# A change to a kernel

A Trainium2 kernel in raw Bass. Each change is traced through the code before it is run; then its result is given, and at the end why.

## The inputs

The reference program's inputs, by name, type and shape:

~~~text
x: float32 [32, 256, 128]
adj: float32 [32, 256, 256]
L0_gnn_w_se: float32 [3, 128]
L0_gnn_b_se: float32 [3]
L0_gnn_conv1_w: float32 [128, 128, 1]
L0_gnn_bn1_g: float32 [128]
L0_gnn_bn1_b: float32 [128]
L0_gnn_bn1_m: float32 [128]
L0_gnn_bn1_v: float32 [128]
L0_gnn_conv2_w: float32 [128, 128, 17]
L0_gnn_bn2_g: float32 [128]
L0_gnn_bn2_b: float32 [128]
L0_gnn_bn2_m: float32 [128]
L0_gnn_bn2_v: float32 [128]
L0_gnn_w_msg: float32 [128, 128]
L0_gnn_b_msg: float32 [128]
L0_gnn_w_ih: float32 [384, 256]
L0_gnn_b_ih: float32 [384]
L0_gnn_w_hh: float32 [384, 128]
L0_gnn_b_hh: float32 [384]
L0_ffn_gate_w: float32 [128, 16]
L0_ffn_gate_b: float32 [16]
L0_ffn_w1: float32 [16, 128, 256]
L0_ffn_w2: float32 [16, 128, 256]
L0_ffn_w3: float32 [16, 256, 128]
L1_gnn_W_t: float32 [128, 128]
L1_gnn_b_t: float32 [128]
L1_gnn_W_h: float32 [128, 128]
L1_gnn_theta: float32 [128, 128]
L1_ffn_gate_w: float32 [128, 8]
L1_ffn_gate_b: float32 [8]
L1_ffn_w1: float32 [8, 128, 512]
L1_ffn_b1: float32 [8, 512]
L1_ffn_w2: float32 [8, 512, 128]
L1_ffn_b2: float32 [8, 128]
L2_gnn_W_rel: float32 [128, 128]
L2_gnn_b_rel: float32 [128]
L2_gnn_W_root: float32 [128, 128]
L2_gnn_ln_gamma: float32 [128]
L2_gnn_ln_beta: float32 [128]
L2_ffn_W_fx: float32 [512, 128]
L2_ffn_b_fx: float32 [512]
L2_ffn_W_x: float32 [512, 128]
L2_ffn_b_x: float32 [512]
L2_ffn_W_slice: float32 [64, 64]
L2_ffn_b_slice: float32 [64]
L2_ffn_temperature: float32 [1, 8, 1, 1]
L2_ffn_hy_in_w: float32 [1168, 512]
L2_ffn_hy_conv_w: float32 [640, 3]
L2_ffn_hy_conv_b: float32 [640]
L2_ffn_hy_dt_bias: float32 [8]
L2_ffn_hy_A_log: float32 [8]
L2_ffn_hy_D: float32 [8]
L2_ffn_hy_fcD_w: float32 [8, 512]
L2_ffn_hy_norm_w: float32 [512]
L2_ffn_hy_out_w: float32 [512, 512]
L2_ffn_out_w: float32 [128, 512]
L2_ffn_out_b: float32 [128]
L3_gnn_Wq: float32 [128, 128]
L3_gnn_Wk: float32 [128, 128]
L3_gnn_Wv: float32 [128, 128]
L3_gnn_Wo: float32 [128, 128]
L3_gnn_bo: float32 [128]
L3_ffn_ln1_w: float32 [128]
L3_ffn_ln2_w: float32 [128]
L3_ffn_wq: float32 [128, 128]
L3_ffn_wk: float32 [64, 128]
L3_ffn_wv: float32 [64, 128]
L3_ffn_wo: float32 [128, 128]
L3_ffn_router_w: float32 [8, 128]
L3_ffn_w1: float32 [8, 341, 128]
L3_ffn_w2: float32 [8, 128, 341]
L3_ffn_w3: float32 [8, 341, 128]
~~~

## The kernel

This version passes the check below. Parts that the changes do not touch are left out, as marked.

~~~python
from contextlib import ExitStack
import numpy as np
import concourse.bass as bass
from concourse import mybir
F32 = mybir.dt.float32
F32R = mybir.dt.float32r
I32 = mybir.dt.int32
U32 = mybir.dt.uint32
ALU = mybir.AluOpType
ACT = mybir.ActivationFunctionType
AX = mybir.AxisListType
ds = bass.ds
P = 128
D = 128
GRAPHS, NODES = 32, 256
TILES = GRAPHS * NODES // P
TURN = 512
TT = TURN // P
TURNS = GRAPHS * NODES // TURN
# ... lines 20 to 29 left out
def then(eng, ins, sem, value):
    ins.then_inc(sem, 1)
    eng.wait_ge(sem, value)
# ... lines 33 to 36 left out
        for name, (rows, cols) in fields.items():
# ... lines 38 to 40 left out
        c, rows, cols = self.at[name]
# ... lines 42 to 44 left out
        for name, (c, rows, cols) in self.at.items():
            out[0:rows, c:c + cols] = np.reshape(arrays[name], (rows, cols))
        return out
LAYOUT = {}
# ... lines 49 to 81 left out
    for _ in range(4):
# ... lines 83 to 89 left out
        ins = v.tensor_scalar(h[:, k, :], c.src[:, t, :], c.rstd[:, ds(t, 1)], c.shift[:, ds(t, 1)],
                              ALU.mult, ALU.add)
    return ins
def finish_rows(v, c, turn, store=True):
# ... lines 94 to 105 left out
def hold(v, c, cell=1):
    v.tensor_copy(c.tick[:, cell:cell + 1], c.tick[:, 0:1])
# ... lines 108 to 110 left out
def wait_past(eng, sem, value):
    if not isinstance(value, int) or value > 0:
        eng.wait_ge(sem, value)
# ... lines 114 to 123 left out
        def sb(name, shape):
            return ctx.enter_context(nc.sbuf_tensor("g0_" + name, shape, F32))
        def sem(name):
            return c.sem("g0_" + name)
        h = sb("h", [P, TT, D])
        hT = [sb(f"hT{i}", [P, TURN]) for i in range(2)]
# ... lines 130 to 145 left out
        B = c.bank
# ... lines 147 to 153 left out
        dist_ps, exp_ready, A_ready = sem("dist_ps"), sem("exp_ready"), sem("A_ready")
# ... lines 155 to 159 left out
        outT_ready, out_ps, x_done = sem("outT_ready"), sem("out_ps"), sem("x_done")
# ... lines 161 to 296 left out
                def to_features(t):
                    pe.wait_ge(h_ready, t + 1)
                    for k in range(TT):
                        ins = pe.transpose(B[0][:, k * P:(k + 1) * P], h[:, k, :], c.ident[:])
                    ins.then_inc(hT_ps, 1)
# ... lines 302 to 392 left out
        def sb(n, shape, dt=F32):
            return ctx.enter_context(nc.sbuf_tensor(f"{name}_{n}", shape, dt))
# ... lines 395 to 407 left out
    E, B = m.count, c.bank
    with ExitStack() as ctx:
        def sb(n, shape, dt=F32):
            return ctx.enter_context(nc.sbuf_tensor(f"{name}_r_{n}", shape, dt))
        def sem(n):
            return c.sem(f"{name}_r_{n}")
        h = [sb(f"h{i}", [P, TT, D]) for i in range(2)]
        hT = [sb(f"hT{i}", [P, TURN]) for i in range(2)]
# ... lines 416 to 428 left out
                def front(t, par):
                    wait_past(v, hT_ps, t - 1)
                    wait_past(v, stored[par], 8 * (t - par))
                    normalise(v, c, t, h[par]).then_inc(h_ready, 1)
# ... lines 433 to 447 left out
                def turn(t, par, first, last):
                    a.wait_ge(hT_ps, t + 1)
                    wait_past(a, logits_ps, t - 1)
                    if "ln2" in w:
                        a.activation(hT[par][:], B[par][:], ACT.Copy, scale=w["ln2"]).then_inc(hT_ready, 1)
                    else:
                        a.activation(hT[par][:], B[par][:], ACT.Copy).then_inc(hT_ready, 1)
# ... lines 455 to 457 left out
                def to_features(t, par):
                    pe.wait_ge(h_ready, t + 1)
                    wait_past(pe, hT_ready, t - 1)
                    for k in range(TT):
                        ins = pe.transpose(B[par][:, k * P:(k + 1) * P], h[par][:, k, :], c.ident[:])
                    ins.then_inc(hT_ps, 1)
# ... lines 464 to 474 left out
def moe_slots(nc, c, name, m, w, r):
    E, B = m.count, c.bank
    N = TILES * E
    halves = [(i * 512, min(512, N - i * 512)) for i in range(-(-N // 512))]
    with ExitStack() as ctx:
        def sb(n, shape, dt=F32):
            return ctx.enter_context(nc.sbuf_tensor(f"{name}_s_{n}", shape, dt))
        def sem(n):
            return c.sem(f"{name}_s_{n}")
# ... lines 484 to 496 left out
        step, filled, upto_ready, shifted, exp_ready, chosen_ready, rank_ps = (
# ... lines 498 to 504 left out
        with nc.Block() as block:
# ... lines 506 to 526 left out
            def _(v):
# ... lines 528 to 563 left out
                now, far = 0, 1
                while far < TILES:
                    v.tensor_copy(scan[1 - now][:, 0:far, :], scan[now][:, 0:far, :])
                    done(v.tensor_tensor(scan[1 - now][:, far:, :], scan[now][:, far:, :], scan[now][:, 0:TILES - far, :], ALU.add))
                    now, far = 1 - now, far * 2
# ... lines 569 to 574 left out
                at, far = 0, 1
                while far < E:
                    v.tensor_copy(ends[1 - at][:, 0:far], ends[at][:, 0:far])
                    done(v.tensor_tensor(ends[1 - at][:, far:], ends[at][:, far:], ends[at][:, 0:E - far], ALU.add))
                    at, far = 1 - at, far * 2
# ... lines 580 to 606 left out
def moe_inverse(nc, c, name, m, w, r):
    B = c.bank
    STEPS = TT * m.top
    with ExitStack() as ctx:
        def sb(n, shape, dt=F32):
            return ctx.enter_context(nc.sbuf_tensor(f"{name}_i_{n}", shape, dt))
        def sem(n):
            return c.sem(f"{name}_i_{n}")
# ... lines 615 to 624 left out
                def turn(t, par, first, last):
                    wait_past(v, used_ps, t - 1)
                    for i in range(STEPS):
                        at, k = ds(t * TT + i % TT, 1), i // TT
                        v.tensor_scalar(lanes[par][:, i, :], w["lane_no"], r.lane[k][:, at], None, ALU.is_equal)
                        ins = v.tensor_scalar(tiles[par][:, i, :], w["tile_no"], r.tile[k][:, at], pair1[k][:, at],
                                              ALU.is_equal, ALU.mult)
                    ins.then_inc(hot_ready, 1)
# ... lines 633 to 643 left out
                def turn(t, par, first, last):
                    pe.wait_ge(hot_ready, t + 1)
                    for i in range(STEPS):
                        ins = pe.matmul(B[0][:, 0:m.tiles], lanes[par][:, i, :], tiles[par][:, i, :],
                                        start=(first and i == 0), stop=(last and i == STEPS - 1))
                    ins.then_inc(used_ps, 1)
                every_turn(pe, turn)
def moe_experts(nc, c, name, m, w, r):
    E, NCH, B = m.count, m.chunks, c.bank
    Q = 4
    QUADS = m.tiles // Q
    split = m.width > 512
    w1 = w["w1"].rearrange("p (e h) -> p e h", e=E)
    w3 = w["w3"].rearrange("p (e c d) -> p e c d", e=E, c=NCH)
    LAG_T, LAG_Y = 2, 3
    with ExitStack() as ctx:
        def sb(n, shape, dt=F32):
            return ctx.enter_context(nc.sbuf_tensor(f"{name}_e_{n}", shape, dt))
        def sem(n):
            return c.sem(f"{name}_e_{n}")
# ... lines 664 to 689 left out
        with nc.Block() as block:
            @block.gpsimd
            def _(g):
# ... lines 693 to 711 left out
                def quad(q, par, first, last):
# ... lines 713 to 721 left out
            def _(v):
# ... lines 723 to 746 left out
                def quad(q, par, first, last):
# ... lines 748 to 766 left out
            def _(a):
# ... lines 768 to 780 left out
                def quad(q, par, first, last):
# ... lines 782 to 796 left out
            def _(pe):
                def to_features(q, par):
                    pe.wait_ge(gathered[par], 8 * Q * (q - par) + 16 * Q)
                    wait_past(pe, xT_ready, q)
                    for k in range(Q):
                        ins = pe.transpose(B[0][:, k * P:(k + 1) * P], rows_in[par][:, k, :], c.ident[:])
                    ins.then_inc(xT_ps, 1)
# ... lines 804 to 835 left out
                def quad(q, par, first, last):
# ... lines 837 to 852 left out
def moe_combine(nc, c, name, m, w, r):
    with ExitStack() as ctx:
        def sb(n, shape, dt=F32):
            return ctx.enter_context(nc.sbuf_tensor(f"{name}_c_{n}", shape, dt))
        def sem(n):
            return c.sem(f"{name}_c_{n}")
# ... lines 859 to 864 left out
        with nc.Block() as block:
# ... lines 866 to 873 left out
            def _(v):
                def turn(t, par, first, last):
                    rows_ = ds(t * TT, TT)
# ... lines 877 to 898 left out
                def turn(t, par, first, last):
                    a.wait_ge(loaded[par], 8 * m.top * (t - par) + 16 * m.top)
                    for k in range(TT):
                        ins = a.activation(y[par][0][:, k, :], y[par][0][:, k, :], ACT.Copy, scale=r.gate[0][:, ds(t * TT + k, 1)])
                    ins.then_inc(weighted, 1)
                every_turn(a, turn)
LAYOUT["gnn1"] = Layout(theta=(P, D), w_t=(P, D), w_h=(P, D), b_t=(P, D))
def phase_gnn1(nc, c):
# ... lines 907 to 909 left out
    B = c.bank
    with ExitStack() as ctx:
        def sb(n, shape, dt=F32):
            return ctx.enter_context(nc.sbuf_tensor(f"g1_{n}", shape, dt))
        def sem(n):
            return c.sem(f"g1_{n}")
        h = sb("h", [P, TT, D])
        hT = [sb(f"hT{i}", [P, TURN]) for i in range(2)]
# ... lines 918 to 932 left out
        scaled, mixed, neg_ready, exp_ready = sem("scaled"), sem("mixed"), sem("neg_ready"), sem("exp_ready")
        elu_ready, x_sum = sem("elu_ready"), sem("x_sum")
        with nc.Block() as block:
# ... lines 936 to 947 left out
                def turn(t, par, first, last):
                    if not last:
                        degree_norm(t + 1, 1 - par)
                every_turn(g, turn)
            @block.vector
            def _(v):
                v.memset(one[:], 1.0).then_inc(one_ready, 1)
                def front(t, par):
# ... lines 956 to 1016 left out
            def _(pe):
                mm = pe.matmul
                def to_features(t):
                    pe.wait_ge(h_ready, t + 1)
                    wait_past(pe, hT_ready, t)
                    for k in range(TT):
                        ins = pe.transpose(B[0][:, k * P:(k + 1) * P], h[:, k, :], c.ident[:])
                    ins.then_inc(hT_ps, 1)
                def front(t, par):
# ... lines 1026 to 1056 left out
def phase_gnn2(nc, c):
# ... lines 1058 to 1060 left out
    B = c.bank
    def wide(ap):
        return ap[:, None, :].broadcast_to([P, TT, D])
    with ExitStack() as ctx:
        def sb(n, shape, dt=F32):
            return ctx.enter_context(nc.sbuf_tensor(f"g2_{n}", shape, dt))
        def sem(n):
            return c.sem(f"g2_{n}")
# ... lines 1069 to 1071 left out
        hT = [sb(f"hT{i}", [P, TURN]) for i in range(2)]
# ... lines 1073 to 1080 left out
        conv_ps, tail, x_sum = sem("conv_ps"), sem("tail"), sem("x_sum")
        with nc.Block() as block:
# ... lines 1083 to 1089 left out
            def _(g):
                def front(t, par):
                    g.wait_ge(ve2_ready, t + 1)
                    g.tensor_tensor(rstd2[:], ve2[:], c.minus_half[:, 0:TT], ALU.pow).then_inc(rstd2_ready, 1)
                    g.wait_ge(hn_ready, t + 1)
                    then(g, g.tensor_tensor(hg[:], hn[:], wide(w["gamma"]), ALU.mult), hg_ready, t + 1)
                    wait_past(g, conv_ps, t - 1)
                    g.tensor_tensor(h[par][:], hg[:], wide(w["beta"]), ALU.add).then_inc(h_ready, 1)
                front(0, 0)
                def turn(t, par, first, last):
                    if not last:
                        front(t + 1, 1 - par)
                every_turn(g, turn)
            @block.vector
            def _(v):
                def front(t, par):
# ... lines 1106 to 1134 left out
                def turn(t, par, first, last):
                    a.wait_ge(hT_ps, t + 1)
                    a.activation(hT[par][:], B[0][:], ACT.Copy).then_inc(hT_ready, 1)
                    a.wait_ge(agg_ps, t + 1)
                    a.activation(aggT[:], B[1][:], ACT.Copy).then_inc(agg_ready, 1)
# ... lines 1140 to 1166 left out
KC = IN2 // P
# ... lines 1168 to 1174 left out
def phase_ffn2(nc, c):
# ... lines 1176 to 1185 left out
    B = c.bank
    LG = (B[3], B[2])
    def heads(ap):
# ... lines 1189 to 1191 left out
    with ExitStack() as ctx:
        def sb(n, shape, dt=F32):
            return ctx.enter_context(nc.sbuf_tensor(f"f2_{n}", shape, dt))
        def sem(n):
            return c.sem(f"f2_{n}")
        h, hT, xmT = sb("h", [P, TT, D]), sb("hT", [P, TURN]), sb("xmT", [P, KC, TURN])
# ... lines 1198 to 1233 left out
        with nc.Block() as block:
# ... lines 1235 to 1250 left out
            def _(v):
# ... lines 1252 to 1268 left out
                def soft_a(t, k):
                    n = (t * TT + k) * 2
                    v.wait_ge(lg_ps, t * TT + k + 1)
                    bank, lg = LG[k % 2][:], heads(LG[k % 2][:])
# ... lines 1273 to 1282 left out
                def pooled(t, g):
# ... lines 1284 to 1286 left out
                    for a in range(2):
                        rows_ = slice(a * HD2, (a + 1) * HD2)
# ... lines 1289 to 1292 left out
                    for a in range(2):
                        rows_ = slice(a * HD2, (a + 1) * HD2)
# ... lines 1295 to 1301 left out
                def convolve(t, pad, weights, bias, out, k_range, done, n):
                    for tap in range(TAPS2 - 1, -1, -1):
                        for k in k_range:
                            src = pad[:, k, :, tap:tap + SL]
# ... lines 1306 to 1405 left out
            def _(a):
# ... lines 1407 to 1427 left out
                def tail_o(t):
                    a.wait_ge(ot_ps, t + 1)
                    for hh in range(2):
                        rows_ = slice(hh * HD2, (hh + 1) * HD2)
# ... lines 1432 to 1438 left out
                def turn(t, par, first, last):
# ... lines 1440 to 1445 left out
                    a.activation(xpad[:, :, :, TAPS2 - 1:], B[5][:].rearrange("p (k a s) -> p k a s", k=KC, a=2), ACT.Copy).then_inc(xpad_ready, 1)
                    a.wait_ge(bcd_ps, t + 1)
                    a.activation(bcpad[:, :, :, TAPS2 - 1:], B[6][0:NS2, 0:2 * P].rearrange("p (k a s) -> p k a s", k=2, a=2), ACT.Copy)
                    a.activation(dtr[:], B[6][:, 2 * P:2 * P + 2 * HEADS2], ACT.Copy).then_inc(bcd_ready, 1)
# ... lines 1450 to 1466 left out
                    a.activation(xtok[:], B[5][:], ACT.Copy).then_inc(xtok_ready, 1)
# ... lines 1468 to 1486 left out
                    a.activation(tx[:], yg[:], ACT.Square, accum_out=ms[:]).then_inc(ms_ready, 1)
# ... lines 1488 to 1495 left out
            def _(pe):
                mm = pe.matmul
                def to_features(t):
                    pe.wait_ge(h_ready, t + 1)
                    wait_past(pe, swT_ready, t * TT - TT)
                    for k in range(TT):
                        ins = pe.transpose(B[0][:, k * P:(k + 1) * P], h[:, k, :], c.ident[:])
                    ins.then_inc(hT_ps, 1)
                def fx_piece(t, k):
                    pe.wait_ge(hT_ready, t + 1)
                    wait_past(pe, fx_ready, t * TT + k)
                    mm(B[1][:], hT[:, k * P:(k + 1) * P], w["w_fx"], start=True, stop=True).then_inc(fx_ps, 1)
                def xm_piece(t, j):
                    wait_past(pe, xm_ready, t * KC + j)
                    mm(B[2][:], w["w_x"][:, j * P:(j + 1) * P], hT[:], start=True, stop=True).then_inc(xm_ps, 1)
# ... lines 1511 to 1547 left out
                def tail_fin(t):
# ... lines 1549 to 1553 left out
                    ins.then_inc(fin_ps, 1)
# ... lines 1555 to 1561 left out
                def turn(t, par, first, last):
                    more = not last
                    pe.wait_ge(fx_ready, t * TT + TT)
                    wait_past(pe, x_sum, t - 1)
# ... lines 1566 to 1653 left out
                        lg_piece(t + 1, 3)
                    swT_piece(t, par, 3, None)
                every_turn(pe, turn)
                tail_y(TURNS - 1, None)
                tail_o(TURNS - 1, None)
# ... lines 1659 to 1667 stand in the diff
    w = {n: L.view(W, n) for n in L.at}
    B = c.bank
# ... lines 1670 to 1693 stand in the diff
        def sem(n):
# ... lines 1695 to 1726 stand in the diff
                do(t, u - lag)
            elif not first:
                do(t - 1, u - lag + U)
        with nc.Block() as block:
            @block.sync
            def _(sp):
                if not causal:
                    def load(t, par, first, last):
                        if not first:
                            wait_past(sp, low_ready, (t - 1) * U)
# ... lines 1737 to 1739 left out
            def _(g):
                def front(t, par):
                    if causal:
                        g.wait_ge(ve2_ready, t + 1)
                        g.tensor_tensor(rs2[:], ve2[:], c.minus_half[:, 0:TT], ALU.pow).then_inc(rs2_ready, 1)
                    else:
                        g.wait_ge(log_ready, t + 1)
                        g.tensor_tensor(nla[par][:], nla[par][:], minus1[:, 0:1, None].broadcast_to([P, 4, NODES]),
                                        ALU.mult).then_inc(nla_ready, 1)
                if not causal:
                    g.memset(minus1[:], -1.0).then_inc(minus1_ready, 1)
                    g.wait_ge(minus1_ready, 1)
                front(0, 0)
                def turn(t, par, first, last):
                    if not last:
                        front(t + 1, 1 - par)
                every_turn(g, turn)
            @block.vector
            def _(v):
                if not causal:
                    v.memset(tiny[:], 1e-6)
                    v.memset(vv[0][:, :, :, HD_G:], 0.0)
                    v.memset(vv[1][:, :, :, HD_G:], 0.0).then_inc(fill, 1)
                def front_n(t, par):
# ... lines 1764 to 1778 left out
                    then(v, ins, rms, t * 3 + 3)
                    mean_square(v, ve2, mv2, rms2, t, ve2_ready)
                def front_h(t, par):
                    v.wait_ge(rs2_ready, t + 1)
                    wait_past(v, hT_ps, t)
# ... lines 1784 to 1808 stand in the diff
                        other = w["far"][:, c0:c0 + keys] if causal else nla[par][:, 2 * g + qt, :]
# ... lines 1810 to 1828 stand in the diff
                    rows_ = ds(t * TT, TT)
                    if causal:
                        then(v, v.tensor_tensor(c.xs[:], tiles4(FIN[:]), c.X1[:, rows_, :], ALU.add), x_sum, t + 1)
                        v.tensor_tensor(c.X[:, rows_, :], c.X[:, rows_, :], c.xs[:], ALU.add)
                        v.tensor_scalar(c.X1[:, rows_, :], c.xs[:], 1.0, None, ALU.mult)
# ... lines 1834 to 1836 left out
                        then(v, v.tensor_tensor(c.xs[:], c.xs[:], w["bo"][:, None, :].broadcast_to([P, TT, D]), ALU.add), x_done, t + 1)
                        finish_rows(v, c, t)
                front_n(0, 0)
                if causal:
                    front_h(0, 0)
# ... lines 1842 to 1850 stand in the diff
                        new_rows(t, par)
                def turn(t, par, first, last):
                    for u in range(U):
                        if not causal and u == 0:
                            v.wait_ge(nla_ready, t + 1)
                        scores_low(t, par, u)
                        lagged(t, u, LAG_T, first, evac_T)
                        if not first:
                            tail(t - 1, 1 - par, u)
                        if not last:
                            if u == AT["front_n"]:
                                front_n(t + 1, 1 - par)
# ... lines 1863 to 1874 left out
            def _(a):
                def log_adj(t, par):
                    a.wait_ge(adj_ready[par], 8 * (t - par) + 16)
                    a.activation(nla[par][:], nla[par][:], ACT.Ln, bias=tiny[:]).then_inc(log_ready, 1)
                def evac_hT(t, par):
                    a.wait_ge(hT_ps, t + 1)
                    if causal:
# ... lines 1882 to 1890 stand in the diff
                def evac_v(t, par):
                    a.wait_ge(v_ps, t + 1)
                    width = VW if causal else HD_G
# ... lines 1894 to 1911 stand in the diff
                if not causal:
                    a.wait_ge(fill, 1)
# ... lines 1914 to 1948 stand in the diff
                        wait_past(pe, x_sum, t - 2)
                    else:
                        wait_past(pe, onT_ready, t - 1)
                    for k in range(TT):
                        ins = pe.transpose(HT[:, k * P:(k + 1) * P], h[:, k, :], c.ident[:])
                    ins.then_inc(hT_ps, 1)
                def q_proj(t):
                    pe.wait_ge(hT_ready, t + 1)
                    wait_past(pe, v_ready, t)
                    if not causal:
                        wait_past(pe, x_sum, t - 1)
# ... lines 1960 to 1962 left out
                    ins.then_inc(q_ps, 1)
                def k_proj(t):
                    if causal:
                        pe.wait_ge(q_ready, t + 1)
                        mm(B[1][:], w["wk"], hT[:], start=True, stop=True)
                        ins = mm(B[0][:], w["wk_rot"], hT[:], start=True, stop=True)
                    else:
# ... lines 1970 to 1993 stand in the diff
                    wait_past(pe, pt_ready, n)
                    for qt, kt, col in BLOCKS:
# ... lines 1996 to 2034 stand in the diff
                    if u == AT["onT"]:
                        pe.wait_ge(on_ready, t + 1)
                        for k in range(TT):
                            ins = pe.transpose(ONT[:, k * P:(k + 1) * P], on[:, k, :], c.ident[:])
                        ins.then_inc(onT_ps, 1)
                    if u == AT["final"]:
                        pe.wait_ge(onT_ready, t + 1)
# ... lines 2042 to 2076 stand in the diff
          "ffn2": phase_ffn2,
          "gnn3": lambda nc, c: phase_attention(nc, c, "gnn3"), "att3": lambda nc, c: phase_attention(nc, c, "att3")}
PHASES.update({n: (lambda nc, c, n=n: phase_moe(nc, c, n)) for n in MOE})
def program(nc, dram, order):
    with ExitStack() as ctx:
# ... lines 2082 to 2084 left out
        def sb(name, shape, dt=F32):
            return ctx.enter_context(nc.sbuf_tensor(name, shape, dt))
        c.sem = lambda name: ctx.enter_context(nc.semaphore(name))
# ... lines 2088 to 2102 left out
        c.bank = [ctx.enter_context(nc.psum_tensor(f"bank{i}", [P, 512], F32)) for i in range(8)]
        c.dma_sem = {(name, n, i): c.sem(f"{name}_{n}{i}") for name in MOE for n in ("gathered", "scattered") for i in range(2)}
        c.w_ready = {n: c.sem("w_ready_" + n) for n in order}
# ... lines 2106 to 2114 left out
        with nc.Block() as block:
            @block.sync
            def _(sp):
                sp.dma_start(c.block[order[0]], dram[order[0]]).then_inc(c.w_ready[order[0]], 16)
# ... lines 2119 to 2142 left out
                def sem(n):
                    used.append(phase.enter_context(nc.semaphore(n)))
                    return used[-1]
# ... lines 2146 to 2159 left out
def rows(a):
# ... lines 2161 to 2163 left out
    return dict(order=rows(m.count - np.arange(m.count)), tile_no=rows(np.arange(m.tiles)), lane_no=rows(np.arange(P)),
                token1=lane + P * np.arange(TILES) + 1, spare1=2 * TOKENS + lane + P * np.arange(m.tiles) + 1)
def layout_arrays(inp):
# ... lines 2167 to 2178 left out
        first = np.concatenate([a["w1"], a["w2"]], 2) if m.gated else a["w1"]
# ... lines 2180 to 2196 left out
    out["ffn2"] = dict(
        w_fx=a["W_fx"].T, b_fx=rows(a["b_fx"]), w_x=a["W_x"].T, b_x=a["b_x"].reshape(KC, P).T, w_slice=diagonal,
        b_slice=rows(np.tile(a["b_slice"], HEADS2)), temp=rows(a["temperature"]), in_w=chunks(a["hy_in_w"].T),
        conv_x=chunks(conv[:IN2]), convb_x=cb[:IN2].reshape(KC, P).T,
        conv_bc=conv[IN2:].reshape(2, NS2, TAPS2).transpose(1, 0, 2), convb_bc=cb[IN2:].reshape(2, NS2).T,
        dt_bias=rows(np.tile(a["hy_dt_bias"], 2)), a_log=rows(np.tile(a["hy_A_log"], 2)), skip=rows(a["hy_D"]),
        fcd=chunks(a["hy_fcD_w"].T), norm_w=rows(a["hy_norm_w"]), hy_out=chunks(a["hy_out_w"].T),
        out_w=chunks(a["out_w"].T), out_b=rows(a["out_b"]),
# ... lines 2205 to 2211 stand in the diff
    d = np.arange(P) % HD_A
    turned = np.arange(P) // HD_A * HD_A + (d + HD_A // 2) % HD_A
    kv = np.arange(P) // HD_A // 2 * HD_A + d
    angle = np.outer(1.0 / 10000.0 ** (np.arange(0, HD_A, 2, dtype=np.float32) / HD_A),
                     np.arange(NODES, dtype=np.float32))[d % (HD_A // 2)]
    q, k_ = np.arange(P)[:, None], np.arange(NODES)[None, :]
    far = np.concatenate([k_[:, :P] > q, k_ > q + P], 1) * np.float32(1e30)
# ... lines 2219 to 2225 stand in the diff
    first = np.concatenate([a["w1"], a["w3"]], 1)
    out["ffn3"] = dict(ln2=a["ln2_w"], gate_w=a["router_w"].T, w1=first.transpose(2, 0, 1),
                       w3=second.reshape(m.count, m.chunks, P, D).transpose(2, 0, 1, 3), **moe_numbers(m))
    return {n: LAYOUT[n].pack(out[n]) for n in out}
ORDER = ["gnn0", "ffn0", "gnn1", "ffn1", "gnn2", "ffn2", "gnn3", "att3", "ffn3"]
# ... lines 2231 to 2244 left out
~~~

## The check

Each version is built for the chip and then run in the instruction-level simulator with its race detector on. The run must end, and the outputs must be finite and agree with the reference within bounds. A version can fail by a data race, a semaphore race, a deadlock, NaN or inf, wrong values, a read of memory that it has not written, or a refusal by the build. The simulator fills memory that was never written with NaN and refuses most reads of bytes that still belong to an earlier tile.

## Change 1, to the kernel above

~~~diff
--- before.py
+++ after.py
@@ -1659,9 +1659,9 @@
                 tail_p(TURNS - 1, None)
                 tail_fin(TURNS - 1)
 HD_G, HD_A = 16, 32
-LAYOUT["gnn3"] = Layout(wq=(P, D), wk=(P, D), wv=(P, D), qmask=(P, 8), wo=(P, D), bo=(P, D))
+LAYOUT["gnn3"] = Layout(wq=(P, D), wk=(P, D), wv=(P, D), qmask=(P, 2), wo=(P, D), bo=(P, D))
 LAYOUT["att3"] = Layout(ln1=(P, 1), wq=(P, D), wq_rot=(P, D), wk=(P, D), wk_rot=(P, D), wv=(P, D), cos=(P, NODES),
-                        sin=(P, NODES), qmask=(P, 4), far=(P, 384), wo=(P, D))
+                        sin=(P, NODES), far=(P, 384), wo=(P, D))
 def phase_attention(nc, c, name):
     L = LAYOUT[name]
     W = c.block[name]
@@ -1670,24 +1670,31 @@
     causal = name == "att3"
     NH = 4 if causal else 8
     U = 2 * NH
+    QUADS = U // 4
     SPAN = [(0, 128), (128, 256)] if causal else [(0, 256), (256, 256)]
     BLOCKS = [(0, 0, 0), (1, 0, 128), (1, 1, 256)] if causal else [(0, 0, 0), (1, 0, 128), (0, 1, 256), (1, 1, 384)]
     WIDTH = 384 if causal else 512
-    SCORE_BANKS = [B[2], B[3], B[5]]
-    bank_of = [u % 3 for u in range(U)]
-    if U == 16:
-        bank_of[15] = 1
+    SCORE_BANKS = [B[2], B[3], B[5]] if causal else [B[2], B[3], B[5], B[6]]
+    PV_BANK = B[6] if causal else B[7]
+    bank_of = [u % len(SCORE_BANKS) for u in range(U)]
     back = []
     for u in range(U):
         k = 1
         while bank_of[(u - k) % U] != bank_of[u]:
             k += 1
         back.append(k)
-    LAG_T, LAG_PV = 2, 3
+    LAG_T = 2
+    PARITIES = 1 if causal else 2
+    def place(u):
+        quad, j = u // 4, u % 4
+        g, parity = quad // PARITIES, quad % PARITIES
+        return g, j, parity, PARITIES * j + parity
+    def evac_on_act(u):
+        return causal or u % 2 == 1
     if causal:
-        AT = dict(evac=2, oT=3, norm_o=3, onT=4, final=5, rows=5, front_n=0, front_h=1, t=2, hT=2, q=3, rope_q=4, k=5, rope_k=6, v=7)
+        AT = dict(oT=4, norm_o=4, onT=5, final=6, rows=7, front_n=0, front_h=1, t=2, hT=2, q=3, rope_q=4, k=5, rope_k=6, v=7)
     else:
-        AT = dict(evac=2, oT=4, norm_o=5, onT=6, final=8, rows=9, front_n=7, t=8, hT=8, q=9, k=10, v=15)
+        AT = dict(oT=5, norm_o=5, onT=6, final=8, rows=9, front_n=7, t=8, hT=8, q=9, k=10, v=13)
     with ExitStack() as ctx:
         def sb(n, shape, dt=F32):
             return ctx.enter_context(nc.sbuf_tensor(f"{name}_{n}", shape, dt))
@@ -1695,32 +1702,31 @@
             return c.sem(f"{name}_{n}")
         h = sb("h", [P, TT, D])
         hT = sb("hT", [P, TURN])
-        qm = [sb(f"qm{i}", [P, NH, TURN]) for i in range(2)]
+        qm = [sb(f"qm{i}", [P, PARITIES, TURN]) for i in range(2)]
         kT = [sb(f"kT{i}", [P, TURN]) for i in range(2)]
         VW = 32
         vv = [sb(f"v{i}", [P, TT, NH, VW]) for i in range(2)]
         low = [sb(f"low{u}", [P, 2]) for u in range(4)]
         prob = [sb(f"prob{u}", [P, 512]) for u in range(4)]
-        probT = [sb(f"probT{u}", [P, 512]) for u in range(2)]
+        probT = [sb(f"probT{u}", [P, 512]) for u in range(8)]
         sums, rsum = [sb(f"sums{i}", [P, TT, NH]) for i in range(2)], sb("rsum", [P, TT, NH])
-        OB = 1 if causal else 2
-        oe = [sb(f"oe{i}", [P, TURN]) for i in range(OB)]
+        oe = [sb(f"oe{i}", [P, TURN]) for i in range(PARITIES)]
         on, onT = sb("on", [P, TT, D]), sb("onT", [P, TURN])
         if causal:
-            t1, qk = sb("t1", [P, TURN]), sb("qk", [P, TURN])
+            t1 = sb("t1", [P, TURN])
             bn2, mv2, ve2, rs2 = sb("bn2", [P, TT, 6]), sb("mv2", [P, TT, 2]), sb("ve2", [P, TT]), sb("rs2", [P, TT])
         else:
             nla = [sb(f"nla{i}", [P, 4, NODES]) for i in range(2)]
             tiny, minus1 = sb("tiny", [P, 1]), sb("minus1", [P, 1])
         (fill, h_ready, hT_ps, hT_ready, q_ps, q_ready, k_ps, k_ready, v_ps, v_ready, sc_ps, low_ready, exp_ready, pt_ps,
-         pt_ready, pv_ps, oe0_ready, oT_ps, rsum_ready, on_ready, onT_ps, onT_ready, fin_ps, x_sum, x_done) = (sem(n) for n in (
+         pt_ready, pv_ps, oe_ready, oT_ps, rsum_ready, on_ready, onT_ps, onT_ready, fin_ps, x_sum, x_done) = (sem(n) for n in (
              "fill h_ready hT_ps hT_ready q_ps q_ready k_ps k_ready v_ps v_ready sc_ps low_ready exp_ready pt_ps "
-             "pt_ready pv_ps oe0_ready oT_ps rsum_ready on_ready onT_ps onT_ready fin_ps x_sum x_done").split())
+             "pt_ready pv_ps oe_ready oT_ps rsum_ready on_ready onT_ps onT_ready fin_ps x_sum x_done").split())
         if causal:
             (rms, rms2, ve2_ready, rs2_ready, rope) = (sem(n) for n in "rms rms2 ve2_ready rs2_ready rope".split())
         else:
             adj_ready = [sem(f"adj_ready{i}") for i in range(2)]
-            (minus1_ready, log_ready, nla_ready, oe1_ready) = (sem(n) for n in "minus1_ready log_ready nla_ready oe1_ready".split())
+            (minus1_ready, log_ready, nla_ready) = (sem(n) for n in "minus1_ready log_ready nla_ready".split())
         HT, OT, ONT, FIN = (B[7], (B[7],), B[7], B[7]) if causal else (B[0], (B[0], B[1]), B[0], B[1])
         def lagged(t, u, lag, first, do):
             if u >= lag:
@@ -1784,25 +1790,22 @@
                     for k in range(TT):
                         ins = v.tensor_scalar(h[:, k, :], c.X1[:, ds(t * TT + k, 1), :], rs2[:, k:k + 1], None, ALU.mult)
                     ins.then_inc(h_ready, 1)
-                def rope_into(t, n, ps, done, out):
+                def rope_into(t, n, ps, scale, out):
                     v.wait_ge(ps, t + 1)
                     def two(ap):
                         return ap.rearrange("p (g n) -> p g n", g=2)
                     wide = [w[x][:, None, :].broadcast_to([P, 2, NODES]) for x in ("cos", "sin")]
-                    v.tensor_tensor(two(t1[:]), two(B[1][:]), wide[0], ALU.mult)
-                    then(v, v.tensor_tensor(two(B[0][:]), two(B[0][:]), wide[1], ALU.mult), rope, n + 1)
-                    return v.tensor_tensor(out[:], B[0][:], t1[:], ALU.add)
+                    v.scalar_tensor_tensor(two(t1[:]), two(B[1][:]), scale, wide[0], ALU.mult, ALU.mult)
+                    then(v, v.scalar_tensor_tensor(two(B[0][:]), two(B[0][:]), scale, wide[1], ALU.mult, ALU.mult), rope, n + 1)
+                    return v.tensor_tensor(out, B[0][:], t1[:], ALU.add)
                 def rope_q(t, par):
-                    then(v, rope_into(t, t * 3, q_ps, None, qk), rope, t * 3 + 2)
-                    for i in range(NH):
-                        ins = v.tensor_scalar(qm[par][:, i, :], qk[:], w["qmask"][:, i:i + 1], None, ALU.mult)
-                    ins.then_inc(q_ready, 1)
+                    rope_into(t, t * 2, q_ps, -HD_A ** -0.5, qm[par][:, 0, :]).then_inc(q_ready, 1)
                 def rope_k(t, par):
-                    rope_into(t, t * 3 + 2, k_ps, None, kT[par]).then_inc(k_ready, 1)
+                    rope_into(t, t * 2 + 1, k_ps, 1.0, kT[par][:]).then_inc(k_ready, 1)
                 def scores_low(t, par, u):
-                    n, g = t * U + u, u // NH
+                    n, g = t * U + u, place(u)[0]
                     v.wait_ge(sc_ps, n + 1)
-                    hold(v, c, 2 + u % 4)
+                    v.wait_ge(c.w_ready[name], 16)
                     bank = SCORE_BANKS[bank_of[u]]
                     for qt, (c0, keys) in enumerate(SPAN):
                         blk = bank[:, c0:c0 + keys]
@@ -1810,19 +1813,21 @@
                         ins = v.tensor_tensor_reduce(blk, blk, other, 1.0, FLT_MAX, ALU.add, ALU.min, low[u % 4][:, qt:qt + 1])
                     ins.then_inc(low_ready, 1)
                 def evac_T(t, u):
+                    if evac_on_act(u):
+                        return
                     n = t * U + u
                     v.wait_ge(pt_ps, n + 1)
-                    wait_past(v, pv_ps, n - 1)
-                    v.tensor_copy(probT[u % 2][:, 0:WIDTH], B[4][:, 0:WIDTH]).then_inc(pt_ready, 1)
+                    wait_past(v, pv_ps, t * QUADS + u // 4 - 1)
+                    v.tensor_copy(probT[u % 8][:, 0:WIDTH], B[4][:, 0:WIDTH]).then_inc(pt_ready, 1)
                 def norm_o(t, par):
                     v.wait_ge(oT_ps, t + 1)
                     then(v, v.reciprocal(rsum[:], sums[par][:]), rsum_ready, t + 1)
-                    hd, heads = (HD_A, 4) if causal else (HD_G, 4)
-                    for j in range(OB):
-                        some = slice(j * heads, (j + 1) * heads)
+                    hd = HD_A if causal else HD_G
+                    for j in range(PARITIES):
+                        some = slice(j, NH, PARITIES)
                         ins = v.tensor_tensor(on[:].rearrange("p k (i d) -> p k i d", d=hd)[:, :, some, :],
                                               OT[j][:].rearrange("p (k i d) -> p k i d", k=TT, d=32)[:, :, :, 0:hd],
-                                              rsum[:, :, some, None].broadcast_to([P, TT, heads, hd]), ALU.mult)
+                                              rsum[:, :, some, None].broadcast_to([P, TT, 4, hd]), ALU.mult)
                     ins.then_inc(on_ready, 1)
                 def new_rows(t, par):
                     v.wait_ge(fin_ps, t + 1)
@@ -1842,9 +1847,6 @@
                     rope_q(0, 0)
                     rope_k(0, 0)
                 def tail(t, par, u):
-                    if u == AT["evac"] and not causal:
-                        v.wait_ge(pv_ps, (t + 1) * U)
-                        v.tensor_copy(oe[1][:], B[7][:]).then_inc(oe1_ready, 1)
                     if u == AT["norm_o"]:
                         norm_o(t, par)
                     if u == AT["rows"]:
@@ -1882,9 +1884,11 @@
                         a.activation(hT[:], HT[:], ACT.Copy, scale=w["ln1"]).then_inc(hT_ready, 1)
                     else:
                         a.activation(hT[:], HT[:], ACT.Copy).then_inc(hT_ready, 1)
-                def evac_q(t, par, i):
+                def evac_q(t, par):
                     a.wait_ge(q_ps, t + 1)
-                    a.activation(qm[par][:, i, :], B[1][:], ACT.Copy, scale=w["qmask"][:, i:i + 1]).then_inc(q_ready, 1)
+                    for i in range(2):
+                        ins = a.activation(qm[par][:, i, :], B[1][:], ACT.Copy, scale=w["qmask"][:, i:i + 1])
+                    ins.then_inc(q_ready, 1)
                 def evac_k(t, par):
                     a.wait_ge(k_ps, t + 1)
                     a.activation(kT[par][:], B[0][:], ACT.Copy).then_inc(k_ready, 1)
@@ -1894,18 +1898,31 @@
                     a.activation(vv[par][:, :, :, 0:width], B[1][:].rearrange("p (k i d) -> p k i d", k=TT, i=NH), ACT.Copy).then_inc(v_ready, 1)
                 def exp(t, par, u):
                     n = t * U + u
+                    g, _, _, i = place(u)
                     a.wait_ge(low_ready, n + 1)
                     wait_past(a, pt_ps, n - 3)
                     bank = SCORE_BANKS[bank_of[u]]
                     for qt, (c0, keys) in enumerate(SPAN):
                         ins = a.activation(prob[u % 4][:, c0:c0 + keys], bank[:, c0:c0 + keys], ACT.Exp,
                                            bias=low[u % 4][:, qt:qt + 1], scale=-1.0,
-                                           accum_out=sums[par][:, 2 * (u // NH) + qt, u % NH:u % NH + 1])
+                                           accum_out=sums[par][:, 2 * g + qt, i:i + 1])
                     ins.then_inc(exp_ready, 1)
+                def evac_T(t, u):
+                    if not evac_on_act(u):
+                        return
+                    n = t * U + u
+                    a.wait_ge(pt_ps, n + 1)
+                    wait_past(a, pv_ps, t * QUADS + u // 4 - 1)
+                    a.activation(probT[u % 8][:, 0:WIDTH], B[4][:, 0:WIDTH], ACT.Copy).then_inc(pt_ready, 1)
+                def evac_o(t, quad):
+                    n = t * QUADS + quad
+                    g, _, parity, _ = place(4 * quad)
+                    half = quad % 2 * NODES
+                    a.wait_ge(pv_ps, n + 1)
+                    if quad == 0:
+                        wait_past(a, oT_ps, t)
+                    a.activation(oe[parity][:, g * NODES:(g + 1) * NODES], PV_BANK[:, half:half + NODES], ACT.Copy).then_inc(oe_ready, 1)
                 def tail(t, u):
-                    if u == AT["evac"]:
-                        a.wait_ge(pv_ps, (t + 1) * U)
-                        a.activation(oe[0][:], B[6][:], ACT.Copy).then_inc(oe0_ready, 1)
                     if u == AT["onT"]:
                         a.wait_ge(onT_ps, t + 1)
                         a.activation(onT[:], ONT[:], ACT.Copy).then_inc(onT_ready, 1)
@@ -1914,35 +1931,40 @@
                     log_adj(0, 0)
                 evac_hT(0, 0)
                 if not causal:
-                    for i in range(NH):
-                        evac_q(0, 0, i)
+                    evac_q(0, 0)
                     evac_k(0, 0)
                 evac_v(0, 0)
                 def turn(t, par, first, last):
                     for u in range(U):
                         exp(t, par, u)
+                        lagged(t, u, LAG_T, first, evac_T)
+                        if u == 3 and not first:
+                            evac_o(t - 1, QUADS - 1)
+                        elif u % 4 == 3 and u > 3:
+                            evac_o(t, u // 4 - 1)
                         if not first:
                             tail(t - 1, u)
                         if not last:
                             if not causal:
                                 if u == AT["front_n"]:
                                     log_adj(t + 1, 1 - par)
-                                if AT["k"] <= u < AT["k"] + NH // 2:
-                                    evac_q(t + 1, 1 - par, 2 * (u - AT["k"]))
-                                    evac_q(t + 1, 1 - par, 2 * (u - AT["k"]) + 1)
-                                if u == AT["k"] + NH // 2 - 1:
+                                if u == AT["q"]:
+                                    evac_q(t + 1, 1 - par)
+                                if u == AT["k"]:
                                     evac_k(t + 1, 1 - par)
                             if u == AT["hT"]:
                                 evac_hT(t + 1, 1 - par)
                             if u == AT["v"]:
                                 evac_v(t + 1, 1 - par)
                 every_turn(a, turn)
+                for u in range(U - LAG_T, U):
+                    evac_T(TURNS - 1, u)
+                evac_o(TURNS - 1, QUADS - 1)
                 for u in range(U):
                     tail(TURNS - 1, u)
             @block.tensor
             def _(pe):
                 mm = pe.matmul
-                QN = 1 if causal else NH
                 def to_features(t):
                     pe.wait_ge(h_ready, t + 1)
                     if causal:
@@ -1970,24 +1992,26 @@
                         ins = mm(B[0][:], w["wk"], hT[:], start=True, stop=True)
                     ins.then_inc(k_ps, 1)
                 def v_proj(t):
-                    if causal:
-                        pe.wait_ge(k_ready, t + 1)
-                    else:
-                        pe.wait_ge(q_ready, t * NH + NH)
+                    pe.wait_ge(k_ready if causal else q_ready, t + 1)
                     for k in range(TT):
                         ins = mm(B[1][:, k * P:(k + 1) * P], hT[:, k * P:(k + 1) * P], w["wv"], start=True, stop=True)
                     ins.then_inc(v_ps, 1)
-                def scores(t, par, u):
-                    n, g, i = t * U + u, u // NH, u % NH
-                    if u == 0:
-                        pe.wait_ge(q_ready, (t + 1) * QN)
+                def scores(t, par, units):
+                    if units[0] == 0:
+                        pe.wait_ge(q_ready, t + 1)
                         pe.wait_ge(k_ready, t + 1)
-                    wait_past(pe, exp_ready, n - back[u] + 1)
+                    last_of = max(t * U + u - back[u] + 1 for u in units) if isinstance(t, int) else \
+                        t * U + max(u - back[u] + 1 for u in units)
+                    wait_past(pe, exp_ready, last_of)
                     for qt, (c0, keys) in enumerate(SPAN):
-                        q0 = g * NODES + qt * P
-                        ins = mm(SCORE_BANKS[bank_of[u]][:, c0:c0 + keys], qm[par][:, i, q0:q0 + P],
-                                 kT[par][:, g * NODES:g * NODES + keys], start=True, stop=True)
-                    ins.then_inc(sc_ps, 1)
+                        for u in units:
+                            g, j, parity, _ = place(u)
+                            rows_ = slice(32 * j, 32 * j + 32)
+                            q0 = g * NODES + qt * P
+                            ins = mm(SCORE_BANKS[bank_of[u]][:, c0:c0 + keys], qm[par][rows_, parity, q0:q0 + P],
+                                     kT[par][rows_, g * NODES:g * NODES + keys], start=True, stop=True)
+                            if qt == 1:
+                                ins.then_inc(sc_ps, 1)
                 def turn_T(t, u):
                     n = t * U + u
                     pe.wait_ge(exp_ready, n + 1)
@@ -1996,39 +2020,35 @@
                         src = SPAN[qt][0] + kt * P
                         ins = pe.transpose(B[4][:, col:col + P], prob[u % 4][:, src:src + P], c.ident[:])
                     ins.then_inc(pt_ps, 1)
-                def product_v(par_of):
-                    def do(t, u):
-                        n, g, i = t * U + u, u // NH, u % NH
-                        par = par_of(t, u)
-                        pe.wait_ge(pt_ready, n + 1)
-                        if u == 0:
-                            pe.wait_ge(v_ready, t + 1)
-                            wait_past(pe, oe0_ready, t)
-                            if not causal:
-                                wait_past(pe, oe1_ready, t)
-                        q = 32 * (i % 4)
-                        pT = probT[u % 2]
-                        bank = B[6 + i // 4]
-                        for kt in range(2):
+                def product_v(t, par, quad):
+                    n = t * QUADS + quad
+                    pe.wait_ge(pt_ready, t * U + 4 * quad + 4)
+                    if quad == 0:
+                        pe.wait_ge(v_ready, t + 1)
+                    wait_past(pe, oe_ready, n - 1)
+                    half = quad % 2 * NODES
+                    for kt in range(2):
+                        for j in range(4):
+                            u = 4 * quad + j
+                            g, _, _, i = place(u)
+                            pT = probT[u % 8]
+                            out = PV_BANK[32 * j:32 * j + 32, half:half + NODES]
                             if causal and kt == 1:
-                                dst, src = bank[q:q + 32, g * NODES + P:(g + 1) * NODES], pT[:, 256:384]
+                                dst, src = PV_BANK[32 * j:32 * j + 32, half + P:half + NODES], pT[:, 256:384]
                             else:
-                                dst, src = bank[q:q + 32, g * NODES:(g + 1) * NODES], pT[:, kt * 256:kt * 256 + 256]
+                                dst, src = out, pT[:, kt * 256:kt * 256 + 256]
                             ins = mm(dst, vv[par][:, 2 * g + kt, i, :], src, start=(kt == 0), stop=(kt == 1), skip_group_check=True)
-                        ins.then_inc(pv_ps, 1)
-                    return do
+                    ins.then_inc(pv_ps, 1)
                 def tail(t, u):
                     if u == AT["oT"]:
-                        pe.wait_ge(oe0_ready, t + 1)
+                        pe.wait_ge(oe_ready, (t + 1) * QUADS)
                         if causal:
                             if not (isinstance(t, int) and t >= TURNS - 2):
                                 pe.wait_ge(hT_ready, t + 3)
-                        else:
-                            pe.wait_ge(oe1_ready, t + 1)
-                            if not (isinstance(t, int) and t == TURNS - 1):
-                                pe.wait_ge(v_ready, t + 2)
-                                pe.wait_ge(k_ready, t + 2)
-                        for j in range(OB):
+                        elif not (isinstance(t, int) and t == TURNS - 1):
+                            pe.wait_ge(v_ready, t + 2)
+                            pe.wait_ge(k_ready, t + 2)
+                        for j in range(PARITIES):
                             for k in range(TT):
                                 ins = pe.transpose(OT[j][:, k * P:(k + 1) * P], oe[j][:, k * P:(k + 1) * P], c.ident[:])
                         ins.then_inc(oT_ps, 1)
@@ -2042,35 +2062,52 @@
                         for k in range(TT):
                             ins = mm(FIN[:, k * P:(k + 1) * P], onT[:, k * P:(k + 1) * P], w["wo"], start=True, stop=True)
                         ins.then_inc(fin_ps, 1)
+                def front(t, u):
+                    if u == AT["t"]:
+                        to_features(t)
+                    if u == AT["q"]:
+                        q_proj(t)
+                    if u == AT["k"]:
+                        k_proj(t)
+                    if u == AT["v"]:
+                        v_proj(t)
                 if not causal:
                     pe.wait_ge(fill, 1)
                 to_features(0)
                 q_proj(0)
                 k_proj(0)
                 v_proj(0)
-                def turn(t, par, first, last):
-                    pv = product_v(lambda tt, uu: par if tt is t else 1 - par)
+                if not causal:
+                    scores(0, 0, (0, 1))
+                def turn(t, par, first, last):
                     for u in range(U):
-                        scores(t, par, u)
-                        lagged(t, u, LAG_T, first, turn_T)
-                        lagged(t, u, LAG_PV, first, pv)
+                        if causal:
+                            scores(t, par, (u,))
+                            lagged(t, u, LAG_T, first, turn_T)
+                            if u == 2 and not first:
+                                product_v(t - 1, 1 - par, QUADS - 1)
+                            if u == 6:
+                                product_v(t, par, 0)
+                        elif u % 2 == 0:
+                            lagged(t, u, LAG_T, first, turn_T)
+                            if u + 2 < U:
+                                scores(t, par, (u + 2, u + 3))
+                            elif not last:
+                                scores(t + 1, 1 - par, (0, 1))
+                        else:
+                            if u == 3 and not first:
+                                product_v(t - 1, 1 - par, QUADS - 1)
+                            elif u % 4 == 3 and u > 3:
+                                product_v(t, par, u // 4 - 1)
+                            lagged(t, u, LAG_T, first, turn_T)
                         if not first:
                             tail(t - 1, u)
                         if not last:
-                            if u == AT["t"]:
-                                to_features(t + 1)
-                            if u == AT["q"]:
-                                q_proj(t + 1)
-                            if u == AT["k"]:
-                                k_proj(t + 1)
-                            if u == AT["v"]:
-                                v_proj(t + 1)
+                            front(t + 1, u)
                 every_turn(pe, turn)
-                last_pv = product_v(lambda tt, uu: 1)
-                for u in range(U, U + LAG_PV):
-                    if u - LAG_T < U:
-                        turn_T(TURNS - 1, u - LAG_T)
-                    last_pv(TURNS - 1, u - LAG_PV)
+                for u in range(U - LAG_T, U):
+                    turn_T(TURNS - 1, u)
+                product_v(TURNS - 1, 1, QUADS - 1)
                 for u in range(U):
                     tail(TURNS - 1, u)
 PHASES = {"gnn0": phase_gnn0, "gnn1": phase_gnn1, "gnn2": phase_gnn2,
@@ -2205,7 +2242,7 @@
         masks=np.stack([same & (i[:, None] < i[None, :]), same & (i[:, None] > i[None, :])], 1).astype(np.float32))
     a = of("L3_gnn_")
     i = np.arange(P)
-    head = (i[:, None] // HD_G == np.arange(8)[None, :])
+    head = (i[:, None] // HD_G % 2 == np.arange(2)[None, :])
     out["gnn3"] = dict(wq=a["Wq"].T, wk=a["Wk"].T, wv=a["Wv"].T, qmask=head * np.float32(-HD_G ** -0.5), wo=a["Wo"].T,
                        bo=rows(a["bo"]))
     a = of("L3_ffn_")
@@ -2219,7 +2256,7 @@
     out["att3"] = dict(
         ln1=a["ln1_w"], wq=a["wq"].T, wq_rot=a["wq"].T[:, turned], wk=a["wk"].T[:, kv], wk_rot=a["wk"].T[:, kv[turned]],
         wv=a["wv"].T[:, kv], cos=np.cos(angle), sin=np.sin(angle) * np.where(d < HD_A // 2, -1, 1)[:, None],
-        qmask=(np.arange(P)[:, None] // HD_A == np.arange(4)[None, :]) * np.float32(-HD_A ** -0.5), far=far, wo=a["wo"].T)
+        far=far, wo=a["wo"].T)
     m = MOE["ffn3"]
     second = np.zeros((m.count, 3 * P, D), np.float32)
     second[:, 0:m.hidden] = a["w2"].transpose(0, 2, 1)
~~~

### Trace

1. The hunks, in order.
 - Layouts: `qmask` becomes (P,2) in gnn3 and leaves att3.
 - Setup: `QUADS`, four score banks (2,3,5,6) and `PV_BANK` B[7] for gnn3; banks 2,3,5 and B[6] for att3; `place`, `evac_on_act`, new `AT`.
 - Buffers: `qm` has PARITIES planes, `probT` 8 tiles, `oe` PARITIES tiles, `qk` gone, `oe_ready` replaces two semaphores.
 - Vector: `rope_into` uses `scalar_tensor_tensor`; `scores_low` drops `hold` for a `w_ready` wait; `evac_T` takes even units only in gnn3; `norm_o` slices heads by step; the `evac` tail goes.
 - Scalar: `evac_q` does both planes; new `evac_T`, `evac_o`.
 - PE: `scores` on 32-row slices, `product_v` per quad, tail waits, `front`, new order of the turn.
 - Arrays: the masks.

2. Head mapping. In gnn3, u=6 gives quad 1, j=2, g=0, parity 1, i=5. Head 5 holds features 80..95; `rows_` is 64..96 and the mask `i // HD_G % 2` keeps 80..95 for plane 1. `sums` uses column i=5 and `vv` uses head 5. Output goes to partitions 64..95, then `oe[1]`, and after transposition to block j=2 of `OT[1]`. `some = slice(1, 8, 2)` maps block 2 to head 5, so it agrees. u=15 gives g=1, j=3, i=7. In att3, PARITIES=1, i=j and 32 rows are exactly one head, so no mask is needed. The negative scale moves into `-HD_A ** -0.5`, which Python reads as -(32**-0.5), the old mask's value.

3. Rope. `scalar_tensor_tensor` reads one PSUM bank and one SBUF tensor, so the one-PSUM-input rule holds. Counts: q waits 2t+1, k waits 2t+2, with no third increment left. `q_ready` is now 1 per turn in both phases, matching `t + 1` in `scores`, `v_proj` and `k_proj`.

4. Score banks in gnn3. Do concurrent row tiles share a bank? The Trainium skill's PSUM page forbids different row tiles in one bank at once. The pair (2,3) writes B[5] from row tile 2 and B[6] from row tile 3; each unit's two column halves use the same row tile. Reuse: pair (u+2,u+3) waits for exp through unit u-1, and back is 4 everywhere, so units 4,5 wait for exp 0 and 1. In att3, `back` is 2,2,5,3,3,3,3,3; u=2 waits little, but u=1 already waited for exp n-3 on the same queue. `low[u % 4]` and `prob[u % 4]` are also free then; prob is checked by `wait_past(a, pt_ps, n - 3)`. The row starts 0/32/64/96 are the ones the TensorE page allows, for stationary and moving alike.

5. `pt_ready` with two incrementers. Even units come from Vector, odd from Scalar. Can they overtake? `turn_T(n)` waits `pt_ready` >= n and evac n waits `pt_ps` >= n+1, so the increments alternate strictly. B[4] is never overwritten under a reader.

6. `probT[u % 8]`: unit u reuses the tile of u-8, quad n-2. The wait `t * QUADS + u // 4 - 1` is n-1 completions, meaning quads through n-2. It closes.

7. PV bank. Suspicion: `wait_past(pe, oe_ready, n - 1)` leaves evac_o(n-1) possibly reading the other half of the same bank while PE writes. That would be a bank conflict. Another wait must be found. In gnn3 product_v(q) also waits `pt_ready` >= t*16+4q+4, which needs unit 4q+3. That unit is odd, so Scalar copies it at its step 4q+5; evac_o(q-1) stands at Scalar step 4q+3, earlier on a strict FIFO. For q=0, evac_o(t-1,3) is at step 3 and unit 3's copy at step 5. In att3 all copies are Scalar's: product(t,0) needs unit 3 (step 5), after evac_o(t-1,1) at step 3; product(t,1) needs unit 7 (step 1 of the next turn), after evac_o(t,0) at step 7. The read is finished each time.

8. Accumulation in PV. `start` at kt=0 clears bits in one quadrant j over the whole bank, per the PSUM page. The other half's group has ended and been read, so only bits are lost. The four j groups are in different quadrants. Causal kt=1 adds only into the upper 128 columns, whose bits kt=0 set.

9. `oe` reuse: quad 0 waits `oT_ps` >= t, so turn t-1's transposes are done; later quads follow in Scalar's order. PE's `oT` waits (t+1)*QUADS, covering every column of both tiles.

10. Deadlock walk, gnn3, middle turn. PE step 0: turn_T(14) of t-1, scores(2,3). Units 0,1 were issued at step 14 before, after q (9) and k (10) were evacuated. Step 1: turn_T(15). Step 3: product(t-1,3) needs unit 15's copy, Scalar step 1. Scalar step 3 then drains it; exp(3) before it needs scores from PE step 0. PE step 5: `oT` needs that drain. Vector 5 norm_o, PE 6 onT, Scalar 6, PE 8 final, Vector 9 rows. q_proj at PE 9 waits `x_sum` from Vector 9, whose scores_low(9) was issued at PE 6. v_proj at 13 waits `q_ready` of Scalar step 9. No cycle.

11. att3: PE 2 product(t-1,1), Scalar 3 drain, PE 4 `oT`, which also waits for hT of turn t+1 (PE 2, Scalar 2). Vector 4 does norm_o then rope_q; PE 5 onT and k_proj; PE 6 product(t,0) needs unit 3 (Scalar 5, turn_T(3) at PE 5); final at 6, rows at 7. Scalar 7's evac_o(t,0) needs PE 6. B[7] passes from HT to OT to ONT to FIN under waits, and the next to_features waits `x_sum`. The walk ends without a cycle.

12. Single-buffer neighbours. `vv[1-par]` is rewritten at Scalar 13 (7 in att3), after evac_o(t-1, last) at step 3 waited for the last product reading it. `kT` and `qm` of that parity were last read by scores of t-1, long consumed. B[0]/B[1] as OT wait `k_ready` and `v_ready`.

13. Epilogue. PE runs turn_T for the last two units, then product_v with par 1 (turn 15); Scalar copies its units and drains. Vector's closing `evac_T` calls are left out; the printed name and signature are unchanged.

14. `hold` removed. Its tick cell has no printed reader in this phase. The two reduces write disjoint columns and different `low` cells, reading what `sc_ps` covers. The `w_ready` wait is for a single DMA's 16 and is monotone. The reason for `hold` is not printed.

15. Space: `probT` adds 12 KiB per partition; `qm` gives back 24 KiB in gnn3 and 12 KiB in att3, where `qk` gives 2 more. No growth. The stepped slice with a trailing `None` has four dimensions, as before.

16. Weighing: no fault found. The riskiest new access is product_v writing the bank half beside the one evac_o reads; `pe.wait_ge(pt_ready, t * U + 4 * quad + 4)` closes it through Scalar's order. Residual doubt rests on the removed `hold` and on the builder taking the 32-row operands at partition 96. The forecast is a pass.

Verdict before the run: it passes the check (chance of passing: 77 in 100).

### Result

The version failed with a data race.

~~~text
PsumBankConflict: PSUM bank conflict (core 0): PE WRITE(bank7) and the earlier DVE READ(bank7) both use PSUM bank 7, partitions 0-31, and nothing orders them: the earlier instruction is DVE instruction #6983 and engine PE is only synchronized with DVE instructions through #6982.
Prior Instruction I-18230 : DVE TensorTensor wait:S[att3_fin_ps]>=15 out=[dt.float32@xs_set:[[512, 128], [1, 512]]] in=[dt.float32@bank7_set:[[512, 128], [1, 512]], dt.float32@X1_set+7168:[[8192, 128], [1, 512]]] op=AluOpType.add  update:S[att3_x_sum]++1
Current Instruction I-19504 :  PE Matmult wait:S[att3_oe_ready]>=32 out=[dt.float32@bank7_set:[[512, 128], [1, 128]]] in=[dt.float32@ident_set:[[128, 128], [1, 128]], dt.float32@att3_oe0_set:[[512, 128], [1, 128]]] start_tensor_calc=True stop_tensor_calc=True is_transpose=True tile_size=(128, 128) tile_position=(0, 0) 
~~~

## Trying a fix

The message sets the turn 15 `oT` transposes (`oe_ready` >= 32 is (15+1)*2) against Vector's `x_sum` add of turn 14 (`fin_ps` >= 15). In att3, `OT[0]` and `FIN` are both bank 7. Earlier turns get the ordering from `to_features(t + 2)`, whose `x_sum` wait reaches t, but the `t >= TURNS - 2` branch has no such call. Vector's last increment that PE follows is `low_ready` of unit 7, in `scores_low`; `new_rows(14)` comes after it at step 7. The change set this off through `evac_on_act`: Vector's closing `pt_ready` increments, probably behind the old step 5 rows, are gone. Step 11 checked only middle turns. PE must wait for `x_sum` >= t before `oT`. In gnn3 Vector still copies unit 14, after step 9.

~~~diff
--- before.py
+++ after.py
@@ -2046,4 +2046,6 @@
                             if not (isinstance(t, int) and t >= TURNS - 2):
                                 pe.wait_ge(hT_ready, t + 3)
+                            else:
+                                pe.wait_ge(x_sum, t)
                         elif not (isinstance(t, int) and t == TURNS - 1):
                             pe.wait_ge(v_ready, t + 2)
~~~

The `oT` of turn 15 now waits for `x_sum` >= 15, which the add of turn 14 raises after reading bank 7. Its `fin_ps` comes from PE step 6 of turn 15, so no cycle forms. For turn 14 the wait is 14, already due from turn 14's step 7. The next increment in each case needs a later PE matmul, so the counts do not race. Remaining risk: wrong values, compared only at the end. Chance of passing: 88 in 100.

The patched version passed the check.

The run confirms that the wait on `x_sum` closes the conflict, and the check found no second fault; the patched version was not run on a chip. The patch cures the fault and gives up only the overlap of the last `oT` with the previous add; at t=14 it adds nothing new. "The change set this off through `evac_on_act`" is incomplete: `rows=7` was needed too. For gnn3, the place of unit 14's copy was a guess at left-out lines.

## Why change 1 failed

In att3 two lines of the change had to meet. Before it, `rows=5` put the add ahead of Vector's `scores_low` for units 6 and 7, and the exps that PE follows wait for their `low_ready`. That order held wherever Vector's closing copies stood. With `rows=7` the add comes after the last `scores_low`, and with `evac_on_act` true for causal no Vector copy follows it. Either line alone would likely have left a Vector increment behind the add for PE to reach; the place of the closing copies rests on left-out lines. At t=14 the `scores_low` calls of turn 15 still cover the read.

The deciding rule is that two engines must not use one bank and quadrant unordered, whichever bytes they touch; it stands on the Trainium skill's PSUM page. That page makes an overlap harmful on a chip; whether the long chain lets the add finish first was not run.

The trace in hindsight. Step 11 went wrong: "B[7] passes from HT to OT to ONT to FIN under waits, and the next to_features waits `x_sum`". For a middle turn those waits do put OT after the read of the previous turn's FIN, but a middle turn was made to stand for all. In the last turn there is no next `to_features`.

Step 13 walked the epilogue's units and drains but not the B[7] handover in `tail(TURNS - 1, u)`. The printed guard `if not (isinstance(t, int) and t >= TURNS - 2)` shows that the wait disappears there. Setting `rows=7` beside the last `scores_low`, and `return` in Vector's `evac_T` for causal, would have shown that nothing PE waits on before the last `oT` follows the add. Step 16's "no fault found" falls with it. The counts in steps 4, 6, 7 and 15 hold on recount.

To carry over. When a change moves a PSUM read later in a turn, or moves copies off the reading engine, check for the last turns, where a guard skips the usual wait, which semaphore still orders that read before the next write to its bank.
